# A change to a kernel

A Trainium2 kernel in raw Bass. Each change is traced through the code before it is run; then its result is given, and at the end why.

## The inputs

From the reference program:

~~~python
kernel_name = 'mk_sandwich_d1_jaxref_r4_6669b2'
~~~

The reference program's inputs, by name, type and shape:

~~~text
L0_attn_x: float32 [8, 512, 256]
L0_attn_w_q: float32 [256, 1024]
L0_attn_w_kv: float32 [256, 2048]
L0_attn_w_out: float32 [1024, 256]
L0_attn_b_out: float32 [256]
L0_attn_scale: float32 [1, 16, 1, 1]
L0_ffn_w1_w: float32 [1024, 256]
L0_ffn_w1_s: float32 [1024]
L0_ffn_w2_w: float32 [1024, 256]
L0_ffn_w2_s: float32 [1024]
L0_ffn_h1_w: float32 [1024, 1024]
L0_ffn_h1_s: float32 [1024]
L0_ffn_h2_w: float32 [1024, 1024]
L0_ffn_h2_s: float32 [1024]
L0_ffn_w3_w: float32 [256, 1024]
L0_ffn_w3_s: float32 [256]
~~~

## The kernel

This version passes the check below. Parts that the changes do not touch are left out, as marked.

~~~python
import concourse.bass as bass
from concourse import mybir
from contextlib import ExitStack
import numpy as np
B, S, D, H, DH = 8, 512, 256, 16, 64
HP = H // 2
NT = S // 128
HID = 1024
KH = HID // 128
EPS = 1e-5
TINY = 1e-24
TOP = 80.0
NG = B * H
NP = B * HP
# ... lines 15 to 22 stand in the diff
    def __init__(self, engine, sems):
        self.e, self.sems, self.seen = engine, sems, {}
    def wait_ge(self, name, value):
        if value > self.seen.get(name, 0):
            self.e.wait_ge(self.sems[name], value)
            self.seen[name] = value
class Semaphores(dict):
    def __init__(self, nc, ctx):
        super().__init__()
        self.nc, self.ctx = nc, ctx
    def __missing__(self, name):
        self[name] = self.ctx.enter_context(self.nc.semaphore("s_" + name))
# ... lines 35 to 38 left out
def slot(i):
    g, c = divmod(i, 2)
    return g, c, g // H, i % 8, i < NU
def tiles_of(i):
    todo = {6: [(i // 8 + 2, 0)], 0: [(i // 8 + 1, 1)], 1: [(i // 8 + 1, 2)], 2: [(i // 8 + 1, 3)]}.get(i % 8, [])
    return [NT * Q + t for Q, t in todo if Q < NQ]
def values_of(i):
    Q = i // 8 + 1
    return 2 * Q + i % 8 - 3 if i % 8 in (3, 4) and Q < NQ else None
def pair_of(i):
    n = 2 * (i // 8) + {0: 1, 5: 2}.get(i % 8, NP)
    return n if n < NP else None
def quad_of(i):
    n = (i - 15) // 8
    return n if i % 8 == 7 and 0 <= n < NQ else None
def bank_plan():
    order = [(u, -2) for u in [("x", 0), ("x", 1)] + [("qk", t) for t in range(NT)]]
    order += [(u, -1) for u in [("v", 0), ("Tk", 0), ("Tq", 0), ("v", 1), ("qk", NT)]]
    for i in range(SLOTS):
# ... lines 58 to 67 left out
        if i == NU - 3:
            order += [(("x3", 0), i), (("x3", 1), i)]
        if i in FLAG_AT:
            order.append((("flag", FLAG_AT.index(i)), i))
    order += [(("flag", 2), SLOTS), (("flag", 3), SLOTS)]
    order += [(("x3", n), SLOTS + n) for n in range(2, 2 * B)]
    plan, last, free = {}, {}, {0: -3, 1: -3, 2: -3}
    for n, (user, i) in enumerate(order):
        bank = user[1] % 2 if user[0] == "x3" else 2 if i == SLOTS else min(free, key=free.get)
# ... lines 77 to 80 left out
def wait_bank(q, user):
    bank, before = PLAN[user]
    if before is not None:
# ... lines 84 to 100 left out
        elif kind == "flag":
            q.wait_ge("flag", n + 1)
# ... lines 103 to 109 left out
def free0(q):
    q.wait_ge("v", 4 * 4 * B)
    q.wait_ge("qk", NQ * NT)
def free1(q):
    free0(q)
    q.wait_ge("Tq", NP)
    q.wait_ge("Tk", NP)
def free2(q):
    q.wait_ge("pv", NU)
    q.wait_ge("ph", NU)
    q.wait_ge("pl", NU)
    q.wait_ge("ssum", NQ * NT)
def free3(q):
# ... lines 123 to 141 stand in the diff
    return 24 * b + 8 * n + m + 1
def last_bank(M, b, t):
    if b == B - 1:
        return (M.WB + M.TB)[t][:, 0:256]
    return M.WB[t // 2][:, (t % 2) * 256:(t % 2) * 256 + 256]
def wait_last(q, b, n):
    if n == 0:
        q.wait_ge("w3", NT * b)
    else:
        q.wait_ge("grp", grp(b, n - 1, KH - 1))
def sync_program(q, M):
    e, S = q.e, q.sems
# ... lines 154 to 163 left out
    def stack(n, odd):
        g, own = 2 * n + odd, slice(64 * odd, 64 * odd + 64)
# ... lines 166 to 170 left out
        e.dma_start(to[0:64, :, :], M.turned[own, 1:4, :].bitcast(f32)).then_inc(S[f"k{n % 2}{odd}0"], 16)
        e.dma_start(to[64:128, 0:2, :], M.turned[own, 0:3:2, :].bitcast(f32)).then_inc(S[f"k{n % 2}{odd}1"], 16)
    def take_sums(g):
        n, odd = divmod(g, 2)
        row, to = slice(64 - odd, 65 - odd), slice(64 * odd, 64 * odd + 64)
        q.wait_ge("ev", g + 1)
        q.wait_ge("rp", n - 1)
        e.dma_start(M.Dp[to, n % 2, :], M.Ev[row, g % 4, :].rearrange("p (a b) -> p a b", b=8)
                    ).then_inc(S[f"dp{n % 2}{odd}"], 16)
# ... lines 180 to 182 left out
    def spread_rec(n):
        q.wait_ge(f"rw{n % 2}", 16 * (n // 2 + 1))
        q.wait_ge("on", 2 * (n - 1))
        for odd in range(2):
            row = M.rows[n][64 * odd:64 * odd + 64, :].rearrange("a b -> (a b)").unsqueeze(0)
            e.dma_start(M.Rb[64 * odd:64 * odd + 64, n % 2, :], row.to_broadcast([64, 512])
                        ).then_inc(S[f"rb{n % 2}{odd}"], 16)
    def load_xr(b):
        q.wait_ge("x1", 16 * b)
# ... lines 192 to 194 left out
    def store_x1(b):
        q.wait_ge("x1r", NT * b + NT)
        e.dma_start(M.x1[b], M.xr[:, :, :]).then_inc(S["x1"], 16)
    def load_xv(b):
        if b >= 2:
            q.wait_ge(f"store{b % 2}", 16 * (b // 2))
        q.wait_ge("x1", 16 * (b + 1))
        free0(q)
        e.dma_start(M.xv[:, b % 2, :, :], M.x1[b]).then_inc(S[f"x1{b % 2}"], 16)
# ... lines 204 to 208 left out
    for name, dst, src in M.constants:
        e.dma_start(dst, src).then_inc(S["cst"], 16)
    for odd in (0, 1):
        stack(0, odd)
    for i in range(SLOTS):
        g, c, b, r, live = slot(i)
        i32_, pb = i % 32, i // 32 - 1
        if i in (5, 6):
            load_wo(i - 3)
        if i % 2 == 0 and 0 <= i // 2 - 2 < NG:
            take_sums(i // 2 - 2)
        if i % 4 == 0 and 0 <= i // 4 - 2 < NP:
            spread_rec(i // 4 - 2)
        if pair_of(i) is not None:
            stack(pair_of(i), 0)
        late = 2 if i % 8 == 2 else 1
        if i >= late and i % 8 in (2, 6) and pair_of(i - late) is not None:
# ... lines 226 to 233 stand in the diff
            load_x(1)
        if b + 2 < B and i32_ == 27:
# ... lines 236 to 246 stand in the diff
        e.dma_start(M.out[B - 1][:, t0:t1, :], M.xv[:, (B - 1) % 2, t0:t1, :]).then_inc(S["last"], 16)
def pool_program(q, M):
    e, S = q.e, q.sems
    e.memset(M.ident[:, :], 0.0).then_inc(S["c0"])
    e.memset(M.half[:, :], -0.5).then_inc(S["c0"])
    e.memset(M.ones[:, :], 1.0).then_inc(S["one"])
    for part, value in enumerate((1.0, 0.0)):
        e.memset(M.V[:, :, part, 64:65].bitcast(f32), value).then_inc(S["vc"])
    q.wait_ge("c0", 2)
    e.affine_select(out=M.ident[:, :], in_=M.ident[:, :], compare_op=ALU.not_equal, fill=1.0, base=0,
                    pattern=[[-1, 128]], channel_multiplier=1).then_inc(S["c1"])
# ... lines 258 to 261 left out
    def norm_root(b):
        q.wait_ge("ve", b + 1)
        e.tensor_tensor(M.rd[:, :], M.ve[:, :], M.half[:, 0:NT], ALU.pow).then_inc(S["rd"])
    def head_root(u):
        ss, rs, qd = M.ss[:, u % 2, :], M.rs[:, u % 2, :], (u // NT) % 4
        q.wait_ge("ssum", u + 1)
        e.tensor_scalar_max(ss, ss, TINY).then_inc(S["smax"])
        q.wait_ge("smax", u + 1)
        q.wait_ge("qkn", u - 1)
        e.tensor_tensor(rs, ss, M.half[:, :], ALU.pow).then_inc(S["rs"])
        q.wait_ge("rs", u + 1)
        q.wait_ge("eq", 3)
# ... lines 274 to 281 stand in the diff
    def ln1b(b, t):
        q.wait_ge("rd", b + 1)
        e.tensor_scalar(M.xt[:, t, :], M.xt[:, t, :], M.mv[:, t, 0:1], M.rd[:, t:t + 1],
                        ALU.subtract, ALU.mult).then_inc(S["xn"])
    def add_x(b, t):
        q.wait_ge("yn", NT * b + t + 1)
        q.wait_ge("xr", 16 * (b + 1))
        e.tensor_tensor(M.xr[:, t, :], M.xr[:, t, :], M.y[:, t, :], ALU.add).then_inc(S["x1r"])
    def norm_root3(b):
        q.wait_ge("ve3", b + 1)
        e.tensor_tensor(M.rd[:, :], M.ve[:, :], M.half[:, 0:NT], ALU.pow).then_inc(S["rd3"])
# ... lines 293 to 296 left out
        q.wait_ge("ve4", B + t)
        e.tensor_tensor(M.rd2[:, t:t + 1], M.ve2[:, t:t + 1], M.half[:, 0:1], ALU.pow).then_inc(S["rd4"])
    def store(b):
        q.wait_ge("x2", NT * b + NT)
        e.dma_start(M.out[b], M.xv[:, b % 2, :, :]).then_inc(S[f"store{b % 2}"], 16)
    norm_root(0)
    for t in range(NT + 1):
        head_root(t)
    for i in range(SLOTS):
        g, c, b, r, live = slot(i)
        i32_, pb = i % 32, i // 32 - 1
# ... lines 308 to 314 stand in the diff
        if 0 <= pb < B - 1 and i32_ == 12:
            for t in range(NT):
                add_x(pb, t)
        for u in tiles_of(i):
# ... lines 319 to 328 stand in the diff
                if n == 1:
                    if b and m == NT - 1:
                        out_root4(b - 1)
                    elif b and m == KH - 1:
                        store(b - 1)
                if n == 2 and b + 1 < B and m == 2:
                    norm_root3(b + 1)
    for t in range(NT):
        last_root(t)
    q.wait_ge(f"store{B % 2}", 16 * (B // 2))
    q.wait_ge(f"store{(B - 1) % 2}", 16 * (B // 2 - 1))
    q.wait_ge("last", 32)
def act_program(q, M):
    e, S = q.e, q.sems
    e.dma_start(M.bb[:, :], M.bout).then_inc(S["bb"], 16)
    e.dma_start(M.es[:, :], M.scale).then_inc(S["sc"], 16)
    q.wait_ge("sc", 16)
# ... lines 346 to 385 left out
    def evacuate(g):
        q.wait_ge("pv", 2 * g + 2)
        q.wait_ge("on", 2 * (g // 2 - 1))
        q.wait_ge("wl", WPOS[6])
        e.activation(M.Ev[:, g % 4, :], M.OB[:, :], ACT.Copy).then_inc(S["ev"])
    def copy_piece(n):
        raw, src = M.raw[n], M.pieces[n]
        e.dma_start(raw, src).then_inc(S["raw"], 16)
    def load_piece(n):
        layer = layer_of(n)
        if layer < 2:
            free_quad(q, NQ - 4 + n // 3)
        else:
# ... lines 399 to 404 stand in the diff
            q.wait_ge("xT3", 2 * b + k + 1)
            if b:
                q.wait_ge("grp", grp(b - 1, 0, KH - 1))
            free1(q)
            e.activation(M.xh3[:, k, :], M.TB[bank][:, :], ACT.Copy).then_inc(S["xh3"])
    def gate(b, n, m):
        u = m % 2
        q.wait_ge("grp", grp(b, n, m))
        q.wait_ge("cst", 64)
        if n == 0:
            q.wait_ge("ed", 8 * b + m - 1)
            free1(q)
            e.activation(M.gg[:, u, :], M.FB[(2 * m) % 4][:, :], ACT.Silu,
                         scale=M.sc["s1"][:, m:m + 1]).then_inc(S["ea"])
        else:
            q.wait_ge("hl", hcount(b, n, m) - 2)
            e.activation(M.hr[:, u, :], M.FB[m % 4][:, :], ACT.Gelu,
                         scale=M.sc["t1" if n == 1 else "t2"][:, m:m + 1]).then_inc(S["ea"])
    def high0(b, m):
        q.wait_ge("ed", 8 * b + m + 1)
        q.wait_ge("w3", NT * b)
        (free3 if b % 2 else free2)(q)
        e.activation(M.hh[b % 2][:, m, :], M.hr[:, m % 2, :], ACT.Copy).then_inc(S["hh0"])
# ... lines 428 to 441 left out
    for i in range(SLOTS):
# ... lines 443 to 448 left out
            p_high(i)
        if i % 2 and 0 <= i // 2 - 1 < NG:
            evacuate(i // 2 - 1)
        if i < 3:
            split_w(4 + i)
        if i in (5, 6, 12, 13):
            split_wo(i - 5 if i < 7 else i - 10)
        for u in tiles_of(i):
            square(u)
        if values_of(i) is not None:
            v_high(values_of(i))
# ... lines 460 to 469 stand in the diff
            load_piece(LOADS.index(i))
        if i == NU - 3:
# ... lines 472 to 479 stand in the diff
                gate(b, n, m)
                if n == 0 and m == KH - 1:
# ... lines 482 to 490 stand in the diff
        for odd in range(2):
            for part in range(2):
                q.wait_ge(f"k{n % 2}{odd}{part}", 16 * (n // 2 + 1))
def vector_program(q, M):
    e, S = q.e, q.sems
    def scales():
        e.memset(M.eq[:, :, :, :, :].rearrange("p a b c d -> p (a b c d)"), 1.0).then_inc(S["eq"])
        q.wait_ge("es", 1)
        for j in range(2):
            q.wait_ge("eq", 1)
            e.tensor_copy(M.eq[:, :, j, 0, :], M.es[:, :].rearrange("p (a b d) -> p a b d", a=4, b=2)[:, :, j, :]
                          ).then_inc(S["eq"])
        e.tensor_scalar(M.sh[:, :], M.es[:, :], -1.0, TOP, ALU.mult, ALU.add).then_inc(S["sh"])
        q.wait_ge("sh", 1)
        e.tensor_scalar_min(M.sh[:, :], M.sh[:, :], 0.0).then_inc(S["sh"])
    def stats(src, t, st, mv, name, n):
        e.bn_stats(st[:, t, :], src).then_inc(S[name + "a"])
        q.wait_ge(name + "a", n)
        e.bn_aggr(mv[:, t, :], st[:, t, :]).then_inc(S[name + "b"])
    def ln1(b, t):
        q.wait_ge("x", 16 * (b + 1))
        q.wait_ge("xn", NT * b)
        stats(M.xt[:, t, :], t, M.st, M.mv, "ln1", NT * b + t + 1)
        if t == NT - 1:
            q.wait_ge("ln1b", NT * b + NT)
            e.tensor_scalar_add(M.ve[:, :], M.mv[:, :, 1], EPS).then_inc(S["ve"])
    def ln1b(b, t):
        q.wait_ge("rd", b + 1)
        e.tensor_scalar(M.xt[:, t, :], M.xt[:, t, :], M.mv[:, t, 0:1], M.rd[:, t:t + 1],
                        ALU.subtract, ALU.mult).then_inc(S["xn"])
    def x_low(b, k):
# ... lines 522 to 524 left out
        e.tensor_tensor(M.xl[:, k, :], M.G[bank][:, :], M.xh[:, k, :].bitcast(f32), ALU.subtract).then_inc(S["xl"])
    def split_w(n):
        qd, k = divmod(n, 2)
        q.wait_ge("wh", WPOS[n])
        e.tensor_tensor(M.wl[:, qd, k, :], M.stage[n], M.wh[:, qd, k, :].bitcast(f32),
                        ALU.subtract).then_inc(S["wl"])
    def split_wo(k):
        o = slice(2 * k, 2 * k + 2)
        q.wait_ge("wh", 9 + k)
        e.tensor_tensor(M.ol[:, o, :], M.ostage[k % 2], M.oh[:, o, :].bitcast(f32), ALU.subtract).then_inc(S["wl"])
# ... lines 535 to 538 left out
    def head_scale(u):
# ... lines 540 to 545 left out
        e.tensor_tensor(M.qk[:, Q % 2, t, :].rearrange("p (h d) -> p h d", d=DH),
                        M.G[bank][:, :].rearrange("p (h d) -> p h d", d=DH), r, ALU.mult).then_inc(S["qkn"])
    def v_low(n):
# ... lines 549 to 551 left out
        for src, hi, lo in M.v_move(bank, n):
            e.tensor_tensor(lo, src, hi.bitcast(f32), ALU.subtract).then_inc(S["vl"])
    def turn_low(n, j):
# ... lines 555 to 558 left out
        e.tensor_tensor(M.turned[:, low, :], M.G[bank][:, :], M.turned[:, high, :].bitcast(f32), ALU.subtract
                        ).then_inc(S["tlk" if j else "tlq"])
    def p_low(u):
        q.wait_ge("ph", u + 1)
        q.wait_ge("pv", u - 2)
        e.tensor_tensor(M.Pl[:, u % 3, :], M.P[:, u % 2, :], M.Ph[:, u % 3, :].bitcast(f32),
                        ALU.subtract).then_inc(S["pl"])
    def invert(n):
        for odd in range(2):
            q.wait_ge(f"dp{n % 2}{odd}", 16 * (n // 2 + 1))
        if n >= 2:
            q.wait_ge(f"rw{n % 2}", 16 * (n // 2))
        e.reciprocal(M.Rp[:, n % 2, :], M.Dp[:, n % 2, :]).then_inc(S["rp"])
    def normal(n):
        q.wait_ge("nl", n - 1)
        for odd in range(2):
            own = slice(64 * odd, 64 * odd + 64)
            q.wait_ge(f"rb{n % 2}{odd}", 16 * (n // 2 + 1))
            q.wait_ge("ev", 2 * n + odd + 1)
            e.tensor_tensor(M.on[own, n % 2, :], M.Ev[own, (2 * n + odd) % 4, :], M.Rb[own, n % 2, :],
# ... lines 579 to 585 stand in the diff
        n = 2 * Q + half
        y = M.y[:, 2 * half:2 * half + 2, :]
        q.wait_ge("out", n + 1)
        if Q % 4 == 0:
            q.wait_ge("bb", 16)
            q.wait_ge("wl", WPOS[7])
            q.wait_ge("x1r", NT * (Q // 4))
        q.wait_ge("yb", n - 1)
        e.tensor_tensor(y, M.G[PLAN["y", n][0]][:, :].rearrange("p (a b) -> p a b", a=2),
                        y if Q % 4 else M.bb[:, :].unsqueeze(1).to_broadcast([128, 2, 256]), ALU.add).then_inc(S["yb"])
    def finish(b, t):
        q.wait_ge("yb", 8 * b + 7 + t // 2)
        stats(M.y[:, t, :], t, M.st2, M.mv2, "ln2", NT * b + t + 1)
        if t == NT - 1:
            q.wait_ge("ln2b", NT * b + NT)
            e.tensor_scalar_add(M.ve2[:, :], M.mv2[:, :, 1], EPS).then_inc(S["ve2"])
    def out_scale(b, t):
        q.wait_ge("rd2", b + 1)
        e.tensor_scalar(M.y[:, t, :], M.y[:, t, :], M.mv2[:, t, 0:1], M.rd2[:, t:t + 1],
                        ALU.subtract, ALU.mult).then_inc(S["yn"])
    def finish2(b, t):
        out_scale(b, t)
        q.wait_ge("yn", NT * b + t + 1)
        q.wait_ge("xr", 16 * (b + 1))
        e.tensor_tensor(M.xr[:, t, :], M.xr[:, t, :], M.y[:, t, :], ALU.add).then_inc(S["x1r"])
    def count_piece(n):
        layer = layer_of(n)
        q.wait_ge(f"f{n}", 16)
        q.wait_ge("cnt", n)
        words = M.flat_place[n].bitcast(mybir.dt.uint16)
        e.tensor_scalar(M.junk[:, :], words[:, 0:2048:2], 0.0, None, ALU.not_equal, ALU.add,
                        accum_out=M.cnt[:, n:n + 1]).then_inc(S["cnt"])
        if n + 1 == FIRST[layer] + COUNT[layer]:
            q.wait_ge("cnt", n + 1)
            e.reduce_sum(M.tot[:, layer:layer + 1], M.cnt[:, FIRST[layer]:n + 1], AX.X).then_inc(S["tot"])
    def flag(layer):
        q.wait_ge("fsum", layer + 1)
        bank = PLAN["flag", layer][0]
        e.tensor_copy(M.flag[:, layer:layer + 1], M.G[bank][:, 0:1]).then_inc(S["flag"])
        if layer == 3:
            q.wait_ge("flag", 4)
            e.reduce_sum(M.any[:, :], M.flag[:, :], AX.X).then_inc(S["any"])
    def norm3(b, t):
        q.wait_ge(f"x1{b % 2}", 16 * (b // 2 + 1))
        q.wait_ge("xn3", NT * b)
        stats(M.xv[:, b % 2, t, :], t, M.st, M.mv, "ln3", NT * b + t + 1)
        if t == NT - 1:
            q.wait_ge("ln3b", NT * b + NT)
            e.tensor_scalar_add(M.ve[:, :], M.mv[:, :, 1], EPS).then_inc(S["ve3"])
    def norm3b(b, t):
        q.wait_ge("rd3", b + 1)
        q.wait_ge("xT3", 2 * b)
        free1(q)
        e.tensor_scalar(M.xn[:, t, :], M.xv[:, b % 2, t, :], M.mv[:, t, 0:1], M.rd[:, t:t + 1],
                        ALU.subtract, ALU.mult).then_inc(S["xn3"])
    def x3_low(b):
        for k in range(2):
            bank = PLAN["x3", 2 * b + k][0]
            q.wait_ge("xh3", 2 * b + k + 1)
            e.tensor_tensor(M.xl3[:, k, :], M.TB[bank][:, :], M.xh3[:, k, :].bitcast(f32),
                            ALU.subtract).then_inc(S["xl3"])
    def gate(b, m):
        u = m % 2
        q.wait_ge("grp", grp(b, 0, m))
        q.wait_ge("ea", hcount(b, 0, m))
        q.wait_ge("hl", hcount(b, 0, m) - 2)
        e.scalar_tensor_tensor(out=M.hr[:, u, :], in0=M.FB[(2 * m + 1) % 4][:, :], scalar=M.sc["s2"][:, m:m + 1],
                               in1=M.gg[:, u, :], op0=ALU.mult, op1=ALU.mult).then_inc(S["ed"])
    def halves(b, n, m):
        dst = (b + n) % 2
        hi, lo, raw = M.hh[dst][:, m, :], M.hl[dst][:, m, :], M.hr[:, m % 2, :]
        if n == 0:
            q.wait_ge("hh0", 8 * b + m + 1)
        else:
            q.wait_ge("ea", hcount(b, n, m))
            wait_last(q, b, n)
            (free3 if dst else free2)(q)
            e.tensor_copy(hi, raw).then_inc(S["hh"])
            q.wait_ge("hh", 16 * b + 8 * (n - 1) + m + 1)
        wait_last(q, b, n)
        (free3 if dst else free2)(q)
        e.tensor_tensor(lo, raw, hi.bitcast(f32), ALU.subtract).then_inc(S["hl"])
    def finish4(b, t):
# ... lines 669 to 675 stand in the diff
        if b == B - 1:
            q.wait_ge("ln4b", NT * b + t + 1)
            e.tensor_scalar_add(M.ve2[:, t:t + 1], M.mv2[:, t, 1:2], EPS).then_inc(S["ve4"])
        elif t == NT - 1:
            q.wait_ge("ln4b", NT * b + NT)
            e.tensor_scalar_add(M.ve2[:, :], M.mv2[:, :, 1], EPS).then_inc(S["ve4"])
    def finish4b(b, t):
        q.wait_ge("rd4", b + 1 + (t if b == B - 1 else 0))
        e.tensor_scalar(M.yf[:, t, :], M.yf[:, t, :], M.mv2[:, t, 0:1], M.rd2[:, t:t + 1],
                        ALU.subtract, ALU.mult).then_inc(S["yn4"])
        q.wait_ge("yn4", NT * b + t + 1)
        e.tensor_tensor(M.xv[:, b % 2, t, :], M.xv[:, b % 2, t, :], M.yf[:, t, :], ALU.add).then_inc(S["x2"])
# ... lines 688 to 696 left out
    head_sums(0)
    for t in range(1, NT):
        head_sums(t)
        head_scale(t - 1)
    head_scale(NT - 1)
    v_low(0)
    split_w(2)
    turn_low(0, 1)
    turn_low(0, 0)
    split_w(3)
    v_low(1)
# ... lines 708 to 716 stand in the diff
        if 0 <= i - 1 < NU:
            p_low(i - 1)
        if i < 3:
# ... lines 720 to 728 stand in the diff
                finish(pb, t)
            if i32_ == 12:
                for t in range(NT):
                    out_scale(pb, t)
        if b + 1 < B:
            for t in {3: (0,), 4: (1, 2, 3)}.get(i32_, ()):
                ln1(b + 1, t)
            if i32_ == 21:
                x_low(b + 1, 1)
        for u in tiles_of(i):
            head_sums(u)
        if values_of(i) is not None:
            v_low(values_of(i))
        if pair_of(i) is not None:
            turn_low(pair_of(i), 1)
# ... lines 744 to 782 stand in the diff
                if n == 0:
                    gate(b, m)
                if n or m == KH - 1:
# ... lines 786 to 791 stand in the diff
                if b == 0 and n == 2 and m in (1, 2):
                    count_piece(FIRST[3] + m - 1)
                if b == 0 and n and m == 5:
                    flag(n + 1)
                if n == 1 and b:
                    if m < NT:
                        finish4(b - 1, m)
                    else:
                        finish4b(b - 1, m - NT)
                if n == 2 and b + 1 < B:
                    if m in (1, 2):
                        norm3(b + 1, 2 * m - 2)
                        norm3(b + 1, 2 * m - 1)
                    if m in (4, 5):
                        norm3b(b + 1, 2 * m - 8)
                        norm3b(b + 1, 2 * m - 7)
# ... lines 808 to 814 left out
def tensor_program(q, M):
    e, S = q.e, q.sems
    def x_turn(b, k):
        bank = wait_bank(q, ("x", 2 * b + k))
        q.wait_ge("c1", 1)
        for t in range(NT):
            q.wait_ge("xn", NT * b + t + 1)
            d = e.transpose(M.G[bank][:, t * 128:(t + 1) * 128], M.xt[:, t, k * 128:(k + 1) * 128], M.ident[:, :])
        d.then_inc(S["xT"])
    def project(t, qd, c0, c1, ps):
        xs = slice(t * 128, (t + 1) * 128)
# ... lines 826 to 868 left out
    def values(u):
        g, c = divmod(u, 2)
        Q = g // 4
# ... lines 872 to 876 left out
        q.wait_ge("ev", g)
# ... lines 878 to 884 left out
    def outp(Q, half):
        bank = wait_bank(q, ("y", 2 * Q + half))
        q.wait_ge("nl", 2 * Q + 2)
        q.wait_ge("wh", WO_ALL)
        q.wait_ge("wl", WO_ALL)
        for t in (2 * half, 2 * half + 1):
            ts = slice(t * 128, (t + 1) * 128)
            ps = M.G[bank][:, (t % 2) * 256:(t % 2) * 256 + 256]
            for p in range(2):
                for m, (l, r) in enumerate(((M.nh, M.oh), (M.nl, M.oh), (M.nh, M.ol))):
                    d = e.matmul(ps, l[:, p, ts], r[:, 2 * (Q % 4) + p, :], start=p == 0 and m == 0,
                                 stop=p == 1 and m == 2, skip_group_check=True)
        d.then_inc(S["out"])
    def turn3(b):
        for k in range(2):
            bank = wait_bank(q, ("x3", 2 * b + k))
            q.wait_ge("xn3", NT * b + NT)
            for t in range(NT):
                d = e.transpose(M.TB[bank][:, t * 128:(t + 1) * 128], M.xn[:, t, k * 128:(k + 1) * 128],
                                M.ident[:, :])
            d.then_inc(S["xT3"])
    def wait_group(b, n, m):
# ... lines 907 to 911 left out
        elif n == 0:
            q.wait_ge("exp", NU - 1 + m)
# ... lines 914 to 921 left out
        if m == 0:
            q.wait_ge("flag", n + 1)
            if n == 0:
                q.wait_ge("xl3", 2 * b + 2)
    def flag_sum(layer):
        bank = wait_bank(q, ("flag", layer))
        q.wait_ge("tot", layer + 1)
        q.wait_ge("one", 1)
        e.matmul(M.G[bank][:, 0:1], M.ones[:, :], M.tot[:, layer:layer + 1], start=True, stop=True
                 ).then_inc(S["fsum"])
    def kind(rounded):
        return f32r if rounded else f32
    def group(b, n, m, rounded):
        ms, to = slice(m * 128, (m + 1) * 128), kind(rounded)
        wait_group(b, n, m)
        if n == 0:
            for j, f in enumerate((M.f1, M.f2)):
                ps = M.FB[(2 * m + j) % 4][:, :]
                for k in range(2):
                    w = f[:, k, ms].bitcast(to)
                    e.matmul(ps, w, M.xh3[:, k, :].bitcast(to), start=k == 0, stop=False)
                    d = e.matmul(ps, w, M.xl3[:, k, :].bitcast(to), start=False, stop=k == 1)
                d.then_inc(S["grp"])
            return
        f, src = (M.f3, M.f4)[n - 1], (b + n - 1) % 2
        ps = M.FB[m % 4][:, :]
        for k in range(KH):
            q.wait_ge("hl", hcount(b, n - 1, k))
            w = f[:, k, ms].bitcast(to)
# ... lines 951 to 967 stand in the diff
        for t in range(NT):
            ts = slice(t * 128, (t + 1) * 128)
            ps = last_bank(M, b, t)
            for k in range(KH):
                q.wait_ge("hl", hcount(b, 2, k))
                if t == 0 and k == 0:
                    q.wait_ge("yb", 2 * NQ)
                    q.wait_ge("ev", NG)
                    q.wait_ge("wy", NT * b)
                w = M.f5[:, k, :].bitcast(to)
# ... lines 978 to 993 stand in the diff
                group(b, n, m, rounded)
        if b + 1 < B:
            turn3(b + 1)
        last_tiles(b, rounded)
    def other_batches():
        q.wait_ge("any", 1)
# ... lines 1000 to 1009 stand in the diff
    x_turn(0, 0)
    x_turn(0, 1)
    for t in range(NT):
        qk_tile(t)
    v_tiles(0)
    turn(0, 1)
# ... lines 1016 to 1022 stand in the diff
        if 0 <= i - 2 < NU:
            values(i - 2)
        for u in tiles_of(i):
            qk_tile(u)
        if values_of(i) is not None:
            v_tiles(values_of(i))
        if pair_of(i) is not None:
            turn(pair_of(i), 1)
            turn(pair_of(i), 0)
        if quad_of(i) is not None:
            outp(quad_of(i), 0)
            outp(quad_of(i), 1)
        if b + 1 < B and i % 32 in (19, 20):
# ... lines 1036 to 1051 stand in the diff
        first = 8 * (n // 2 % 2) + 4 * (n % 2)
        hi, lo = (self.V[:, first:first + 4, part, :] for part in range(2))
        src = self.G[bank][:, :].rearrange("p (a b d) -> p a b d", a=4, b=2)
        return [(src[:, :, odd, :], hi[:, :, 65 * odd:65 * odd + 64], lo[:, :, 65 * odd:65 * odd + 64])
                for odd in range(2)]
    def v_operands(self, Q, jt, k):
        at, odd = 8 * (Q % 2) + 2 * jt + k // 2, k % 2
        return self.V[:, at, 0, odd:odd + 128], self.V[:, at, 1, odd:odd + 128]
def attention_memory(M, sb):
    w = sb("w", [128, 4, 2, 2, 768], f32r)
    M.wh, M.wl = w[:, :, 0, :, :], w[:, :, 1, :, :]
    M.xt = sb("xt", [128, NT, 256], f32)
    M.xh = sb("xh", [128, 2, 512], f32r)
    M.xl = sb("xl", [128, 2, 512], f32r)
    M.qk = sb("qk", [128, 2, NT, 512], f32)
    M.sq = sb("sq", [128, 512], f32)
    M.V = sb("V", [128, 2 * NT * 2, 2, 129], f32r)
    M.turned = sb("turned", [128, 4, 512], f32r)
    M.stack = sb("stack", [128, 3, 3, 512], f32r)
    M.P = sb("P", [128, 2, 1024], f32)
    M.Ph = sb("Ph", [128, 3, 1024], f32r)
    M.Pl = sb("Pl", [128, 3, 1024], f32r)
    work = sb("work", [128, 8, 512], f32)
    M.Ev, M.Rb, M.on = work[:, 0:4, :], work[:, 4:6, :], work[:, 6:8, :]
    M.nh = sb("nh", [128, 2, 512], f32r)
    M.nl = sb("nl", [128, 2, 512], f32r)
    M.oh = sb("oh", [128, HP, 256], f32r)
    M.ol = sb("ol", [128, HP, 256], f32r)
    M.y = sb("y", [128, NT, 256], f32)
    M.xr = sb("xr", [128, NT, 256], f32)
    M.bb = sb("bb", [128, 256], f32)
    M.es = sb("es", [128, H], f32)
    M.sh = sb("sh", [128, H], f32)
    M.eq = sb("eq", [128, 4, 2, 2, 2], f32)
    M.ss = sb("ss", [128, 2, 8], f32)
    M.rs = sb("rs", [128, 2, 8], f32)
    M.Dp = sb("Dp", [128, 2, 8], f32)
    M.Rp = sb("Rp", [128, 2, 8], f32)
    flat = work[:, :, :].rearrange("p a b -> p (a b)")
    M.stage = ([M.P[:, i, 0:768] for i in range(2)] + [flat[:, i * 768:(i + 1) * 768] for i in range(5)]
               + [M.y[:, :, :].rearrange("p a b -> p (a b)")[:, 0:768]])
    M.ostage = [M.xr[:, 0:2, :], M.xr[:, 2:4, :]]
def feed_forward_memory(M, sb):
    M.f1 = sb("f1", [128, 2, HID], f32r)
    M.f2 = sb("f2", [128, 2, HID], f32r)
    M.f3 = sb("f3", [128, KH, HID], f32r)
    M.xv = sb("xv", [128, 2, NT, D], f32)
    M.xn = sb("xn", [128, NT, D], f32)
    M.xh3 = sb("xh2", [128, 2, 512], f32r)
    M.xl3 = sb("xl2", [128, 2, 512], f32r)
    M.gg = sb("gg", [128, 2, 512], f32)
    M.hr = sb("hr", [128, 2, 512], f32)
    hh0 = sb("hh0", [128, KH, 512], f32r)
    hl0 = sb("hl0", [128, KH, 512], f32r)
    M.f4 = sb("f4", [128, KH, HID], f32r)
    hh1 = sb("hh1", [128, KH, 512], f32r)
    hl1 = sb("hl1", [128, KH, 512], f32r)
    M.f5 = sb("f5", [128, KH, D], f32r)
    M.yf = sb("yf", [128, NT, D], f32)
    M.s3b = sb("s3b", [128, D], f32)
    M.hh, M.hl = (hh0, hh1), (hl0, hl1)
def build(nc, x, wqkv, wout, bout, scale, w1, w2, h1, h2, w3, s1, s2, t1, t2, s3, out):
    M = Memory()
    M.x, M.wqkv, M.wout, M.bout, M.scale, M.s3, M.out = x, wqkv, wout, bout, scale, s3, out
    M.rows = nc.dram_tensor("rows", (NP, 128, 8), f32, kind="Internal").ap()
    M.x1 = nc.dram_tensor("x1", (B, 128, NT, 256), f32, kind="Internal").ap()
    raw = [nc.dram_tensor(name, s, f32, kind="Internal").ap() for name, s in (
        ("raw1", (128, 2, HID)), ("raw2", (128, 2, HID)), ("raw3", (128, KH, HID)), ("raw4", (128, KH, HID)),
        ("raw5", (128, KH, D)))]
    with ExitStack() as ctx:
        sems = Semaphores(nc, ctx)
        def on(stack):
            return lambda name, shape, dt: stack.enter_context(nc.sbuf_tensor(name, shape, dt))
        M.SB = [ctx.enter_context(nc.psum_tensor(f"pair{i}", [128, 1024], f32)) for i in range(2)]
        M.G = [ctx.enter_context(nc.psum_tensor(f"bank{i}", [128, 512], f32)) for i in range(3)]
        M.OB = ctx.enter_context(nc.psum_tensor("bank3", [128, 512], f32))
        M.FB = [M.SB[i][:, j * 512:j * 512 + 512] for i in range(2) for j in range(2)]
        M.TB, M.WB = M.G[0:2], [M.G[2], M.OB]
        sb = on(ctx)
        M.ident, M.half = sb("ident", [128, 128], f32), sb("half", [128, 8], f32)
        M.cnt, M.tot = sb("cnt", [128, PIECES], f32), sb("tot", [128, 4], f32)
        M.ones, M.junk = sb("ones", [128, 128], f32), sb("junk", [128, 1024], mybir.dt.uint8)
        M.flag, M.any, M.pre = sb("flag", [128, 4], f32), sb("any", [128, 1], f32), sb("pre", [128, 1], f32)
        M.sc = {n: sb("c" + n, [128, KH], f32) for n in ("s1", "s2", "t1", "t2")}
        M.constants = [(n, M.sc[n][:, :], a) for n, a in (("s1", s1), ("s2", s2), ("t1", t1), ("t2", t2))]
        M.st, M.mv = sb("st3", [128, NT, 6], f32), sb("mv3", [128, NT, 2], f32)
        M.ve, M.rd = sb("ve3", [128, NT], f32), sb("rd3", [128, NT], f32)
        M.st2, M.mv2 = sb("st4", [128, NT, 6], f32), sb("mv4", [128, NT, 2], f32)
        M.ve2, M.rd2 = sb("ve4", [128, NT], f32), sb("rd4", [128, NT], f32)
        with ExitStack() as a:
            attention_memory(M, on(a))
        with ExitStack() as a:
            feed_forward_memory(M, on(a))
        M.pieces, M.raw, M.place, M.flat_place = [], [], [], []
        for w, r, f in zip((w1, w2, h1, h2, w3), raw, (M.f1, M.f2, M.f3, M.f4, M.f5)):
            step = 1024 // w.shape[2]
            for k in range(0, w.shape[1], step):
                ks = slice(k, k + step)
# ... lines 1150 to 1169 left out
def kernel(**inputs):
# ... lines 1171 to 1184 left out
    arrays = {
# ... lines 1186 to 1192 left out
        "s1": cols(g["ffn_w1_s"]), "s2": cols(g["ffn_w2_s"]),
# ... lines 1194 to 1204 left out
~~~

## The check

Each version is built for the chip and then run in the instruction-level simulator with its race detector on. The run must end, and the outputs must be finite and agree with the reference within bounds. A version can fail by a data race, a semaphore race, a deadlock, NaN or inf, wrong values, a read of memory that it has not written, or a refusal by the build. The simulator fills memory that was never written with NaN and refuses most reads of bytes that still belong to an earlier tile. The race detector takes semaphore waits and drains, with what follows from them, as order. Queue order serves between TensorE's matmuls and transposes, except in the row-tile case below; on another engine it does not order a compute instruction's write after an earlier compute instruction's read, whatever the distance. It also counts as data races, when nothing orders them, two engines on one PSUM bank and 32-partition quadrant, reads included; two matmuls from different row tiles of one tiling mode into one bank and quadrant; and two Pool instructions in which different Q7 cores both read or both write the same 16 partitions, the cores being counted from each operand's start partition. A wait on an engine's compute instruction covers its earlier compute instructions. Most reads of SBUF or PSUM bytes last written under another tensor's name are refused, padding included.

## Change 1, to the kernel above

~~~diff
--- before.py
+++ after.py
@@ -15,8 +15,8 @@
 NQ = B * 4
 NU = 2 * NG
 SLOTS = NU + 13
-HEAD = NU + 2
 FLAG_AT = (246, 257)
+LATE = NP - 3
 f32, f32r, i32 = mybir.dt.float32, mybir.dt.float32r, mybir.dt.int32
 ALU, ACT, AX = mybir.AluOpType, mybir.ActivationFunctionType, mybir.AxisListType
 class Queue:
@@ -123,19 +123,16 @@
     q.wait_ge("out", 2 * NQ)
     q.wait_ge("on", 2 * NP)
     q.wait_ge("nl", NP)
-def free4(q):
-    q.wait_ge("x1r", NT * B)
 FIRST = {0: 0, 1: 4, 2: 12, 3: 20}
 COUNT = {0: 4, 1: 8, 2: 8, 3: 2}
 PIECES = 22
 def layer_of(n):
     return 0 if n < 4 else 1 if n < 12 else 2 if n < 20 else 3
-LOADS = (223, 226, 227, 231, 234, 235, 239, 242, 243, 247, 250, 251) + tuple(NU + 3 + n for n in range(10))
-COUNTS = (228, 230, 231, 238, 243, 244, 246, 247, 248, 252, 253, 254)
+LOADS = (223, 226, 227, 231, 234, 235, 239, 242, 243, 247, 250, 251)
+COUNTS = (228, 230, 231, 235, 238, 239, 242, 246, 247)
 def copy_at(i):
     n, r = divmod(i - 11, 8)
     return n if r == 0 and 0 <= n < PIECES else None
-MS = ((0, 1), (2,), (3,), (4,), (5,), (6,), (7,))
 def grp(b, n, m):
     return 32 * b + (2 * m + 2 if n == 0 else 8 + 8 * n + m + 1)
 def hcount(b, n, m):
@@ -226,8 +223,6 @@
             stack(pair_of(i - late), 1)
         if i % 4 == 3 and 0 <= i // 4 - 1 < NP:
             store_rec(i // 4 - 1)
-        if i - NU == 10:
-            store_x1(B - 1)
         if 0 <= pb < B - 1 and i32_ == 16:
             store_x1(pb)
         if i == 3:
@@ -236,11 +231,11 @@
             load_x(b + 2)
         if live and i32_ == 28:
             load_xr(b)
-        if i == NU - 11:
-            load_xv(0)
-    free4(q)
+    load_xv(1)
+    free3(q)
     e.dma_start(M.s3b[:, :], M.s3).then_inc(S["s3"], 16)
-    for b in range(1, B):
+    store_x1(B - 1)
+    for b in range(2, B):
         load_xv(b)
     for t0, t1 in ((0, NT - 1), (NT - 1, NT)):
         q.wait_ge("x2", NT * (B - 1) + t1)
@@ -274,8 +269,27 @@
         e.tensor_tensor(rs, rs, M.eq[:, qd, :, :, :].rearrange("p b c d -> p (b c d)"), ALU.mult).then_inc(S["rq"])
     def o_high(n):
         q.wait_ge("on", 2 * n + 2)
-        q.wait_ge("out", 2 * (n // 2) - 2)
+        q.wait_ge("out", 2 * (n // 2))
         e.tensor_copy(M.nh[:, n % 2, :], M.on[:, n % 2, :]).then_inc(S["nh"])
+    def normal(n):
+        q.wait_ge("nl", n - 1)
+        for odd in range(2):
+            own = slice(64 * odd, 64 * odd + 64)
+            q.wait_ge(f"rb{n % 2}{odd}", 16 * (n // 2 + 1))
+            q.wait_ge("ev", 2 * n + odd + 1)
+            q.wait_ge("on", 2 * n + odd)
+            e.tensor_tensor(M.on[own, n % 2, :], M.Ev[own, (2 * n + odd) % 4, :], M.Rb[own, n % 2, :],
+                            ALU.mult).then_inc(S["on"])
+    def o_low(n):
+        q.wait_ge("nh", n + 1)
+        q.wait_ge("out", 2 * (n // 2))
+        e.tensor_tensor(M.nl[:, n % 2, :], M.on[:, n % 2, :], M.nh[:, n % 2, :].bitcast(f32),
+                        ALU.subtract).then_inc(S["nl"])
+    def norm3b(t):
+        q.wait_ge("rd3", 1)
+        free1(q)
+        e.tensor_scalar(M.xn[:, t, :], M.xv[:, 0, t, :], M.mv[:, t, 0:1], M.rd[:, t:t + 1],
+                        ALU.subtract, ALU.mult).then_inc(S["xn3"])
     def out_root(b):
         q.wait_ge("ve2", b + 1)
         e.tensor_tensor(M.rd2[:, :], M.ve2[:, :], M.half[:, 0:NT], ALU.pow).then_inc(S["rd2"])
@@ -308,7 +322,11 @@
         if b + 1 < B and i32_ == 5:
             norm_root(b + 1)
         if i % 4 == 1 and 0 <= i // 4 - 2 < NP:
+            if i // 4 - 2 >= LATE:
+                normal(i // 4 - 2)
             o_high(i // 4 - 2)
+            if i // 4 - 2 >= LATE:
+                o_low(i // 4 - 2)
         if b + 1 < B and i32_ in (5, 12):
             for t in (0, 1) if i32_ == 5 else (2, 3):
                 ln1b(b + 1, t)
@@ -319,10 +337,11 @@
             head_root(u)
         if 0 <= pb < B - 1 and i32_ == 11:
             out_root(pb)
-        if i - NU == 8:
-            out_root(B - 1)
-        if i == NU - 7:
+        if i == NU - 6:
             norm_root3(0)
+            for t in range(NT):
+                norm3b(t)
+    out_root(B - 1)
     for b in range(B):
         for n in range(3):
             for m in range(KH):
@@ -399,6 +418,10 @@
             (free2 if layer == 2 else free3)(q)
         q.wait_ge("raw", 16 * PIECES)
         e.dma_start(M.place[n].bitcast(f32), M.raw[n]).then_inc(S[f"f{n}"], 16)
+    def load_xv0():
+        q.wait_ge("x1", 16)
+        free0(q)
+        e.dma_start(M.xv[:, 0, :, :], M.x1[0]).then_inc(S["x10"], 16)
     def x3_high(b):
         for k in range(2):
             bank = PLAN["x3", 2 * b + k][0]
@@ -460,10 +483,11 @@
         if pair_of(i) is not None:
             turn_high(pair_of(i), 1)
             turn_high(pair_of(i), 0)
-        if HEAD <= i < HEAD + 7:
-            for m in MS[i - HEAD]:
-                gate(0, 0, m)
-                high0(0, m)
+        if i == NU:
+            q.wait_ge("cst", 64)
+            e.activation(M.pre[:, :], M.sc["s1"][:, 0:1], ACT.Silu).then_inc(S["pre"])
+        if i == NU - 10:
+            load_xv0()
         if copy_at(i) is not None:
             copy_piece(copy_at(i))
         if i in LOADS:
@@ -472,8 +496,6 @@
             x3_high(0)
     for b in range(B):
         for n in range(3):
-            if n == 0 and b == 0:
-                continue
             for m in range(KH):
                 if n == 0 and m == KH - 1:
                     high0(b, m - 1)
@@ -482,9 +504,13 @@
                     high0(b, m)
                 elif n == 0 and m:
                     high0(b, m - 1)
+                if b == 0 and n == 0:
+                    load_piece(FIRST[2] + m)
+                if b == 0 and n == 1 and m in (4, 5):
+                    load_piece(FIRST[3] + m - 4)
         if b + 1 < B:
             x3_high(b + 1)
-            q.wait_ge("pre", b)
+            q.wait_ge("pre", b + 1)
             e.activation(M.pre[:, :], M.sc["s1"][:, 0:1], ACT.Silu).then_inc(S["pre"])
 def wait_stacked(q, n):
     if n >= 0:
@@ -579,7 +605,7 @@
                             ALU.mult).then_inc(S["on"])
     def o_low(n):
         q.wait_ge("nh", n + 1)
-        q.wait_ge("out", 2 * (n // 2) - 2)
+        q.wait_ge("out", 2 * (n // 2))
         e.tensor_tensor(M.nl[:, n % 2, :], M.on[:, n % 2, :], M.nh[:, n % 2, :].bitcast(f32),
                         ALU.subtract).then_inc(S["nl"])
     def add_part(Q, half):
@@ -669,7 +695,7 @@
         q.wait_ge("w3", NT * b + (t + 1 if b == B - 1 else NT))
         q.wait_ge("s3", 16)
         q.wait_ge("x2", NT * b)
-        free4(q)
+        free3(q)
         e.tensor_tensor(M.yf[:, t, :], last_bank(M, b, t), M.s3b[:, :], ALU.mult).then_inc(S["wy"])
         q.wait_ge("wy", NT * b + t + 1)
         stats(M.yf[:, t, :], t, M.st2, M.mv2, "ln4", NT * b + t + 1)
@@ -708,9 +734,9 @@
     head_sums(NT)
     split_w(7)
     head_scale(NT)
-    for i in range(SLOTS):
+    for i in range(NU + 2):
         g, c, b, r, live = slot(i)
-        i32_, pb, tail, n = i % 32, i // 32 - 1, i - NU, i // 4 + 1
+        i32_, pb, n = i % 32, i // 32 - 1, i // 4 + 1
         early = i % 4 == 1 and i32_ != 21
         if b + 1 < B and i32_ == 21:
             x_low(b + 1, 0)
@@ -720,9 +746,9 @@
             split_w(4 + i)
         if i in (5, 6, 12, 13):
             split_wo(i - 5 if i < 7 else i - 10)
-        if i % 4 == 2 and 0 <= n - 3 < NP:
+        if i % 4 == 2 and 0 <= n - 3 < LATE:
             o_low(n - 3)
-        if early and 0 <= n - 3 < NP:
+        if early and 0 <= n - 3 < LATE:
             normal(n - 3)
         if 0 <= pb < B - 1:
             for t in {8: (0, 1), 10: (2,), 11: (3,)}.get(i32_, ()):
@@ -744,39 +770,24 @@
             turn_low(pair_of(i), 0)
         for u in tiles_of(i - 1) if i else []:
             head_scale(u)
-        if i % 4 == 1 and not early and 0 <= n - 3 < NP:
+        if i % 4 == 1 and not early and 0 <= n - 3 < LATE:
             normal(n - 3)
         if i % 4 == 3 and 0 <= n - 2 < NP:
             invert(n - 2)
         if quad_of(i) is not None:
             add_part(quad_of(i), 0)
             add_part(quad_of(i), 1)
-        if tail == 8:
-            for t in range(NT):
-                finish(B - 1, t)
-        if tail == 9:
-            for t in range(NT):
-                finish2(B - 1, t)
-        if HEAD <= i < HEAD + 7:
-            for m in MS[i - HEAD]:
-                gate(0, m)
-                halves(0, 0, m)
         if i in COUNTS:
             count_piece(COUNTS.index(i))
-        if i - 1 in FLAG_AT:
-            flag(FLAG_AT.index(i - 1))
-        if i in (NU - 9, NU - 8):
-            norm3(0, 2 * (i - NU + 9))
-            norm3(0, 2 * (i - NU + 9) + 1)
-        if i in (NU - 6, NU - 5):
-            norm3b(0, 2 * (i - NU + 6))
-            norm3b(0, 2 * (i - NU + 6) + 1)
+        if i == FLAG_AT[0] + 1:
+            flag(0)
+        if i in (NU - 8, NU - 7):
+            norm3(0, 2 * (i - NU + 8))
+            norm3(0, 2 * (i - NU + 8) + 1)
         if i == NU - 3:
             x3_low(0)
     for b in range(B):
         for n in range(3):
-            if n == 0 and b == 0:
-                continue
             for m in range(KH):
                 if n == 0 and m == KH - 1:
                     halves(b, n, m - 1)
@@ -786,6 +797,21 @@
                     halves(b, n, m)
                 elif m:
                     halves(b, n, m - 1)
+                if b == 0 and n == 0 and m in (1, 2, 3):
+                    count_piece(8 + m)
+                if b == 0 and n == 0 and m == 4:
+                    invert(NP - 1)
+                if b == 0 and n == 0 and m == 6:
+                    flag(1)
+                if b == 0 and n == 1 and m == 4:
+                    add_part(NQ - 1, 0)
+                    add_part(NQ - 1, 1)
+                if b == 0 and n == 1 and m == 6:
+                    for t in range(NT):
+                        finish(B - 1, t)
+                if b == 0 and n == 2 and m == 3:
+                    for t in range(NT):
+                        finish2(B - 1, t)
                 if b == 0 and n == 1 and m < 4:
                     count_piece(FIRST[2] + 2 * m)
                     count_piece(FIRST[2] + 2 * m + 1)
@@ -951,17 +977,23 @@
             e.matmul(ps, w, M.hh[src][:, k, :].bitcast(to), start=k == 0, stop=False)
             d = e.matmul(ps, w, M.hl[src][:, k, :].bitcast(to), start=False, stop=k == KH - 1)
         d.then_inc(S["grp"])
-    def groups(b, n, ms):
+    def first_layer(n, rounded):
+        for m in range(KH):
+            group(0, n, m, rounded)
+            if n == 1 and m == 1:
+                outp(NQ - 1, 0)
+                outp(NQ - 1, 1)
+            if m == 5:
+                flag_sum(n + 1)
+    def first_batch(n):
         q.wait_ge("flag", n + 1)
         word = e.value_load(M.flag[0:1, n:n + 1].bitcast(i32))
         seen = dict(q.seen)
         with e.If(word != 0):
-            for m in ms:
-                group(b, n, m, False)
+            first_layer(n, False)
         q.seen = dict(seen)
         with e.Else():
-            for m in ms:
-                group(b, n, m, True)
+            first_layer(n, True)
         q.seen = seen
     def last_tiles(b, rounded):
         src, to = b % 2, kind(rounded)
@@ -978,16 +1010,6 @@
                 e.matmul(ps, M.hh[src][:, k, ts].bitcast(to), w, start=k == 0, stop=False)
                 d = e.matmul(ps, M.hl[src][:, k, ts].bitcast(to), w, start=False, stop=k == KH - 1)
             d.then_inc(S["w3"])
-    def last_layer(b):
-        q.wait_ge("flag", 4)
-        word = e.value_load(M.flag[0:1, 3:4].bitcast(i32))
-        seen = dict(q.seen)
-        with e.If(word != 0):
-            last_tiles(b, False)
-        q.seen = dict(seen)
-        with e.Else():
-            last_tiles(b, True)
-        q.seen = seen
     def layers(b, rounded):
         for n in range(3):
             for m in range(KH):
@@ -1000,10 +1022,12 @@
         word = e.value_load(M.any[0:1, 0:1].bitcast(i32))
         seen = dict(q.seen)
         with e.If(word != 0):
+            last_tiles(0, False)
             for b in range(1, B):
                 layers(b, False)
         q.seen = dict(seen)
         with e.Else():
+            last_tiles(0, True)
             for b in range(1, B):
                 layers(b, True)
         q.seen = seen
@@ -1016,7 +1040,7 @@
     turn(0, 0)
     v_tiles(1)
     qk_tile(NT)
-    for i in range(SLOTS):
+    for i in range(NU + 2):
         g, c, b, r, live = slot(i)
         if live:
             scores(i)
@@ -1036,16 +1060,11 @@
             x_turn(b + 1, i % 32 - 19)
         if i == NU - 3:
             turn3(0)
-        if HEAD <= i < HEAD + 7:
-            groups(0, 0, MS[i - HEAD])
-        if i in FLAG_AT:
-            flag_sum(FLAG_AT.index(i))
-    for n in (1, 2):
-        groups(0, n, range(6))
-        flag_sum(n + 1)
-        groups(0, n, range(6, KH))
+        if i == FLAG_AT[0]:
+            flag_sum(0)
+    for n in range(3):
+        first_batch(n)
     turn3(1)
-    last_layer(0)
     other_batches()
 class Memory:
     def v_move(self, bank, n):
~~~

### Trace

1. The hunks in order.
 - Constants: `HEAD` goes, `LATE = NP - 3` = 61 comes. `free4`, `MS` go. `LOADS` keeps 12 entries, `COUNTS` 9.
 - Sync: `load_xv(0)` leaves; after the loop come `load_xv(1)`, `free3`, s3b, `store_x1(B - 1)`, `load_xv(2..)`.
 - Pool: `normal`, `o_low` for n = 61..63, `norm3b` for batch 0, `out_root(B - 1)` after the slots; `o_high` waits `out` for 2*(n//2).
 - Activation: `load_xv0` at 246, a Silu into `M.pre` at 256, pieces 12..21 in batch 0, first-layer gates after the slots.
 - Vector: loop ends at 257; pieces 9..11, `invert(63)`, `flag(1)`, `add_part(31,*)`, `finish(7)`, `finish2(7)` move into batch 0; `finish4` uses `free3`.
 - Tensor: loop ends at 257; `outp(31,*)` and `flag_sum(1)` move into `first_layer`; `last_tiles(0)` moves under `any`.

2. Slot coverage, with NU = 256. Tensor `values(i - 2)` reaches 255 at i = 257. Vector `p_low` reaches 255 at 256. `invert(i//4 - 1)` reaches 62 at 255, and 63 is called at n = 0, m = 4. Vector `normal(60)` is at 249, `o_low(60)` at 250; Pool takes 61, 62, 63 at 253, 257, 261. Quad 30 is at 255 and quad 31 is called explicitly. Nothing is lost or doubled.

3. `on` is now incremented by two engines. Vector gives 122. Pool's first `normal(61)` has `q.wait_ge("on", 2 * n + odd)` = 122, already asked for by `o_high(60)`, so all Vector increments precede Pool's. No mixed wait remains.

4. `nl` also has two writers. Can `nl` >= 61, waited in `normal(62)`, be met by Pool's `o_low(61)` without Vector's `o_low(60)`? The direct waits of `o_low(61)` (`nh` 62, `out` 60) do not exclude it. But `normal(61)` waits `rb1x` 16*31, from `spread_rec(61)`, which waits `rw1`, from `store_rec(61)`. The body of `store_rec` is left out; its data is the result of `invert(61)`, at Vector slot 251, after `o_low(60)` at 250. A wait on Vector's `rp` covers the earlier instruction. That chain orders the increments, as long as the left-out line waits for `rp`, without which the passing code would store unwritten reciprocals.

5. Pool cores. `normal` with odd = 1 starts at partition 64, so its core 0 serves partitions 64-79, which core 4 serves in a full-width instruction. The Trainium skill's GPSIMD page says consecutive Pool instructions are no barrier between cores. Before: the wait for `on` 2n+1 is on Pool's own odd = 0 instruction, and covers everything earlier, `o_low(n - 1)` included (n = 62: value 125, greater than the seen 124, so it is emitted). After: `o_high` waits `on` 2n+2. `o_low` waits `nh` n+1. The pair closes on both sides.

6. Slot reuse. `normal(62)` writes `on` slot 0; its readers `o_high(60)` and `o_low(60)` are covered by steps 4 and 5. `normal(63)` waits `nl` 62, after Pool's `o_low(61)`. `o_high(62)` writes `nh` slot 0 after `out` 62, thus after `outp(30)`, which waited `nl` 62. The new stricter wait: n = 2Q needs `out` 2Q, given at Tensor slot 8Q+7; Pool asks at 8Q+9, Vector's `o_low` at 8Q+10. `outp(Q-1)` needs `o_low(2Q-1)`, at Vector slot 8Q+6, or for Q = 31 at Pool slot 253. No cycle.

7. `load_xv0`. Offsets in bytes: w 0..49152, xt ..53248, xh ..57344, xl ..61440, qk ..77824. f1, f2, f3 fill 49152, so xv half 0 lies on xt and half 1 on xh. `free0` waits `v` 128 and `qk` 128; the last projections are at Tensor slots 242 and 244, before 246. `x1` >= 16 is the first store, and later stores are chained through `load_xr`.

8. Batch 0 normalisation. Vector `norm3` at 248, 249 waits `x10`; Pool at 250 waits `ve3`, `rd3`, `free1` (`Tq`, `Tk` 64, last turned at Tensor slot 248: pair 63). `turn3(0)` at 253 waits `xn3` 4. Vector's first `xn3` increments follow `norm3(1)`, which waits `xn3` 4, so that semaphore has no race, and mv and rd are not overwritten before Pool has read them.

9. Pieces. Loads 243 → count 247 for piece 8, 239 → 242 for piece 6, 231 → 235 for piece 3; all count after their load. `tot` 1 at 235 serves `flag_sum(0)` at 246. Pieces 9..11 at m = 1, 2, 3 give `tot` 2 before `flag_sum(1)` after m = 5 is needed. Vector's `flag(1)` at m = 6 comes before Tensor's `first_batch(1)` waits for it. Pieces 12..19 are loaded in n = 0 under `free2` and counted in n = 1; 20, 21 are loaded at n = 1, m = 4, 5 and counted at n = 2.

10. The tightest possible cycle: Vector's `halves(0,1,0)` writes hh1 and waits `free3`: `out` 64, `on` 128, `nl` 64. `outp(31)` is issued after `group(0,1,1)`, which needs only `hl` of layer 0 and free FB banks. `nl` 64 needs Pool's `normal(63)`, hence `invert(63)`, which Vector issued at n = 0, m = 4. That needs `take_sums(127)`, hence `ev` 128 from Activation slot 257, before its gates. `evacuate(127)` wants `on` 124, Pool's `normal(61)`. No edge points back.

11. Banks. Planned order is flag 1 (257), y 62, 63 (263), flags 2, 3, then x3. Issued order: `flag_sum(1)`, `outp(31,*)`, `flag_sum(2)`, `flag_sum(3)`, `turn3(1)`: the same. If y holds bank 2, `flag_sum(2)` after m = 5 waits for `add_part` at n = 1, m = 4, which needs only `grp(0,1,4)`. The printed picks of `wait_bank` are partly left out. `last_tiles(0)` writes G[2] after `any`, which follows the read of flag 3, and waits `yb` 64 and `ev` 128.

12. `free4` to `free3`. f4 runs 110592..143360, hh1 ..159744, hl1 ..176128, f5 ..184320, yf ..188416, s3b ..189440. y starts at 196736, xr at 200832: neither is touched. yf and s3b lie on oh and ol, read only by `outp`, covered by `out` 64. hl1 lies on Ev, Rb, on and nh, covered by `on`, `nl`, `out`. Does mv2 lose its guard in `finish4(0)`? `finish2` waits `yn` through 32, so each `out_scale` read is finished. st2 and ve2 are covered by `rd2` 8.

13. Ends. `out_root(7)` on Pool waits `ve2` 8, from Vector n = 1, m = 6; `finish2(7)` comes at n = 2, m = 3, and `norm_root3(1)` needs `ve3` from m = 2 after. Sync loads xv(1) before it waits for `free3` and `x1r` 32, so `norm3(1)` at n = 2, m = 1 is fed. `pre` now counts 1 at slot 256, and the later wait is `b + 1`: matched. Under `any`, `last_tiles(0)` takes the exact form whenever any layer's flag is set, which cannot lose accuracy.

14. No fault was found. The riskiest new access is Pool's half-width `normal` write beside full-width Pool instructions, closed by `q.wait_ge("on", 2 * n + odd)`; next the two-engine `nl` count, closed by the `rp`-`rw`-`rb` chain. What remains uncertain is in left-out lines. The forecast is a pass.

Verdict before the run: it passes the check (chance of passing: 82 in 100).

### Result

The version passed the check.

## Why change 1 passed

A near version failed with a data race:

~~~text
RaceCondition: Single-core race (core 0)
WRITE(nh) without proper synchronization with prior op READ(nh) which is PE instruction #5392, but this WRITE is only synchronized with PE instructions through #5389.
Prior Instruction I-18577 :  PE Matmult out=[dt.float32@bank2_set:[[512, 128], [1, 256]]] in=[dt.float32r@ol_set+1024:[[2048, 128], [1, 256]], dt.float32r@nh_set:[[1024, 128], [1, 128]]] start_tensor_calc=False stop_tensor_calc=False tile_size=(128, 128) tile_position=(0, 0) 
Current Instruction I-2638 :  PL TensorCopy wait:S[s_out]>=60 out=[dt.float32r@nh_set:[[1024, 128], [1, 512]]] in=[dt.float32@work_set+3072:[[4096, 128], [1, 512]]]  update:S[s_nh]++1
~~~

From that version to this one:

~~~diff
--- before.py
+++ after.py
@@ -124,6 +124,4 @@
     q.wait_ge("on", 2 * NP)
     q.wait_ge("nl", NP)
-def free4(q):
-    q.wait_ge("x1r", NT * B)
 FIRST = {0: 0, 1: 4, 2: 12, 3: 20}
 COUNT = {0: 4, 1: 8, 2: 8, 3: 2}
@@ -226,6 +224,4 @@
         if i % 4 == 3 and 0 <= i // 4 - 1 < NP:
             store_rec(i // 4 - 1)
-        if i - NU == 10:
-            store_x1(B - 1)
         if 0 <= pb < B - 1 and i32_ == 16:
             store_x1(pb)
@@ -236,7 +232,9 @@
         if live and i32_ == 28:
             load_xr(b)
-    free4(q)
+    load_xv(1)
+    free3(q)
     e.dma_start(M.s3b[:, :], M.s3).then_inc(S["s3"], 16)
-    for b in range(1, B):
+    store_x1(B - 1)
+    for b in range(2, B):
         load_xv(b)
     for t0, t1 in ((0, NT - 1), (NT - 1, NT)):
@@ -272,5 +270,5 @@
     def o_high(n):
         q.wait_ge("on", 2 * n + 2)
-        q.wait_ge("out", 2 * (n // 2) - 2)
+        q.wait_ge("out", 2 * (n // 2))
         e.tensor_copy(M.nh[:, n % 2, :], M.on[:, n % 2, :]).then_inc(S["nh"])
     def normal(n):
@@ -285,5 +283,5 @@
     def o_low(n):
         q.wait_ge("nh", n + 1)
-        q.wait_ge("out", 2 * (n // 2) - 2)
+        q.wait_ge("out", 2 * (n // 2))
         e.tensor_tensor(M.nl[:, n % 2, :], M.on[:, n % 2, :], M.nh[:, n % 2, :].bitcast(f32),
                         ALU.subtract).then_inc(S["nl"])
@@ -608,5 +606,5 @@
     def o_low(n):
         q.wait_ge("nh", n + 1)
-        q.wait_ge("out", 2 * (n // 2) - 2)
+        q.wait_ge("out", 2 * (n // 2))
         e.tensor_tensor(M.nl[:, n % 2, :], M.on[:, n % 2, :], M.nh[:, n % 2, :].bitcast(f32),
                         ALU.subtract).then_inc(S["nl"])
@@ -698,5 +696,5 @@
         q.wait_ge("s3", 16)
         q.wait_ge("x2", NT * b)
-        free4(q)
+        free3(q)
         e.tensor_tensor(M.yf[:, t, :], last_bank(M, b, t), M.s3b[:, :], ALU.mult).then_inc(S["wy"])
         q.wait_ge("wy", NT * b + t + 1)
~~~

The easiest place to break is Pool's write of `M.nh[:, n % 2, :]` for n = 62. Slot 0 was last read by `outp(30, 0)` and `outp(30, 1)`, which raise `out` to 61 and 62. `o_high` now waits `2 * (n // 2)` = 62, so both halves are finished.

The near version waited `2 * (n // 2) - 2` = 60, the `wait:S[s_out]>=60` of I-2638. Its source `work_set+3072` is slot 0 of `M.on`. The prior read uses `ol_set+1024`, index 4 of `M.ol`, which fits `2 * (Q % 4) + p` for Q = 30, p = 0: a matmul of `outp(30, 0)`.

The weak wait also stands in the kernel before the change. There `on` closed it: Vector ran `add_part(30, 1)`, with its wait for `out` 62, at slot 255 and `normal(62)` at slot 257, so Pool's wait for `on` 126 carried that order. The change gives `normal(62)` to Pool and moves `add_part(31, ...)` late; Pool's own `on` increments carry nothing about `outp(30, ...)`. Pool's `o_low` overwrites `nl` under the same condition and has the same stronger wait.

The rule comes from the message: a write must be synchronized with the earlier read on the other engine.

On a chip. No chip run of this version is shown, and a pass in the simulator leaves that open.

The trace in hindsight. The forecast was right. Step 6 decided it: "`o_high(62)` writes `nh` slot 0 after `out` 62, thus after `outp(30)`". It did not see that the old wait relied on Vector's `add_part(30, 1)` standing before `normal(62)`, and step 14 ranked other accesses as riskier.

Step 11 is false in "which needs only `grp(0,1,4)`": `add_part(31, 1)` also waits `out` 64, and `halves(0, 1, 3)` before it waits on `free3` and on a gate needing `grp(0, 1, 3)`.

Step 10 is false in "which needs only `hl` of layer 0 and free FB banks": `first_batch(1)` also waits for `flag` 2, which Vector raises at n = 0, m = 6, so no cycle follows. Step 12 is false in "read only by `outp`": Vector's `split_wo` also reads `M.oh`; `outp` waits for `wl` at `WO_ALL`, so `out` 64 still covers that read.

Step 4 rested on the left-out body of `store_rec`; steps 10 and 11 rested partly on left-out lines of `wait_group`, `bank_plan` and `wait_bank`. The pass settles the doubts about the two-engine `nl` count, the cycle and the bank order for the simulator only.

To carry over. When work moves from one engine to another, recount each reuse wait that was too weak by itself and held only because the old engine had already waited for the reader; here `out` had to rise from 60 to 62.
